# A change to a kernel

A Trainium2 kernel in raw Bass. Each change is traced through the code before it is run; then its result is given, and at the end why.

## The inputs

From the reference program:

~~~python
kernel_name = 'mk_xattn_ffn_d1_seqx_r4_e65c50'
~~~

The reference program's inputs, by name, type and shape:

~~~text
x: float32 [4, 512, 512]
fside_BxS2xS2_0: float32 [4, 512, 512]
ctx_1024: float32 [4, 512, 256]
L0_ffn_router_w: float32 [512, 8]
L0_ffn_gate_proj: float32 [8, 512, 256]
L0_ffn_up_proj: float32 [8, 512, 256]
L0_ffn_down_proj: float32 [8, 256, 512]
~~~

## The kernel

This version passes the check below. Parts that the changes do not touch are left out, as marked.

~~~python
from contextlib import ExitStack
from functools import partial
import concourse.bass as bass
from concourse import mybir
F32 = mybir.dt.float32
F16 = mybir.dt.float16
BF16 = mybir.dt.bfloat16
I32 = mybir.dt.int32
ALU = mybir.AluOpType
ACT = mybir.ActivationFunctionType
AX = mybir.AxisListType
P = 128
LN_EPS = 1e-5
EPS = 1e-6
QMAX = 127.0
ROUND = 12582912.0
X_SCALE = 256.0
# ... lines 18 to 30 stand in the diff
            "scores B", "rows 1", "scores A", "a transposed", "w2 scale row", "w2 transposed", "product 2", "x transposed",
            "w1 transposed", "w1 scale row"]
TWO_AHEAD = {
    "load x", "load w1", "load w2", "load expert 0", "high 0", "low 0", "load expert 1", "high 1", "low 1",
# ... lines 35 to 45 left out
class Signals:
    def __init__(self, nc, ctx):
        self.nc, self.ctx, self.made = nc, ctx, {}
# ... lines 49 to 52 left out
class Ring:
    def __init__(self, psum, filled, taken, batches, order, taker_orders, uses):
        self.psum, self.filled, self.taken, self.batches, self.uses = psum, filled, taken, batches, uses
        self.order = [name for name in order if name in uses]
        assert sum(uses.values()) % 2 == 0
        for other in taker_orders:
            assert [name for name in other if name in uses] == self.order
# ... lines 60 to 71 left out
        n, bank = self.before(stage, u, b)
# ... lines 73 to 75 left out
    def empty(self, eng, stage, u, b):
        n, bank = self.before(stage, u, b)
# ... lines 78 to 81 left out
def upto(b, per_batch, j=None):
    return b * per_batch + (per_batch if j is None else j + 1)
def is_first(b):
    return isinstance(b, int) and b == 0
def block_kernel(nc, x, w1, w2, router_w, gate_w, up_w, down_w, out):
    B, T, D = x.shape
    O1 = w1.shape[1]
    I = w2.shape[2]
    E, _, F = gate_w.shape
    J = T // P
    C = D // P
    IC = I // P
    FC = F // P
    NT = B * J
    N = B * T
    TOPK = 2
    TILES = (N * TOPK + E * (P - 1)) // P
# ... lines 99 to 105 stand in the diff
        def ps(name):
            return ctx.enter_context(nc.psum_tensor(name, [P, 2, 512], F32))
        sem = Signals(nc, ctx)
        gu_hi = sb("gu_hi", [P, E, C, 2 * F], F16)
        gu_lo = sb("gu_lo", [P, E, C, 2 * F], BF16)
# ... lines 111 to 131 stand in the diff
            return t[:, b] if isinstance(b, int) else t[:, bass.ds(b, 1)].squeeze(1)
        def row_of(t, b):
            return t[b] if isinstance(b, int) else t[bass.ds(b, 1)].squeeze(0)
        zeros = sb("zeros", [P, D], F32)
        part1 = ExitStack()
        def tmp(name, shape, dt):
            return part1.enter_context(nc.sbuf_tensor(name, shape, dt))
# ... lines 139 to 146 left out
        av = tmp("av", [P, J, I], F32)
        rows2 = tmp("rows2", [P, 2, I], F32)
        row_w2 = tmp("row_w2", [P, D], F32)
        aqT = tmp("aqT", [P, IC, T], BF16)
# ... lines 151 to 157 stand in the diff
        mv = tmp("mv", [P, 2, J, 2], F32)
        rstd = tmp("rstd", [P, 2, J], F32)
        shift = tmp("shift", [P, 2, J], F32)
        amax = [tmp(f"amax{k}", [P, 2, n], F32) for k, n in ((0, C), (1, IC))]
        ratio = [tmp(f"ratio{k}", [P, n], F32) for k, n in ((0, C), (1, IC))]
        smooth = [tmp(f"smooth{k}", [P, 2, n], F32) for k, n in ((0, C), (1, IC))]
        rmax = tmp("rmax", [P, 2, 2, J], F32)
        scale = tmp("scale", [P, 2, 2, J], F32)
# ... lines 166 to 172 stand in the diff
                       down_w.rearrange("e (c p) d -> e p c d", p=P))
        def staged(m):
            return stage[:, m % 3].rearrange("p (c f) -> p c f", c=C if m % 3 < 2 else FC)
        def parts(b, m):
            e = b * EPB + m // 3
            if m % 3 < 2:
                cols = slice(m % 3 * F, (m % 3 + 1) * F)
# ... lines 180 to 204 left out
        def _(sp):
            sp.dma_start(rw[:], router_w.rearrange("(c p) e -> p c e", p=P)).then_inc(sem("router_in"), 16)
            def load_x(b):
                if not is_first(b):
                    sp.wait_ge(sem("xn_ready"), upto(b, J) - J)
                sp.dma_start(x_in[:], row_of(x_dram, b)).then_inc(sem("x_in"), 16)
            def load_w1(b):
                if not is_first(b):
                    sp.wait_ge(ring_q.filled, ring_q.before("w1 transposed", C - 1, b - 1)[0] + 1)
                sp.dma_start(w1_in[:], row_of(w1_dram, b)).then_inc(sem("w1_in"), 16)
            def load_w2(b):
                if not is_first(b):
                    sp.wait_ge(ring_q.filled, ring_q.before("w2 transposed", IC - 1, b - 1)[0] + 1)
# ... lines 218 to 226 stand in the diff
                    sp.wait_ge(sem("lo_done"), upto(b, PPB, m) - 3)
                sp.dma_start(staged(m), row_of(expert_dram[m % 3], b * EPB + m // 3)).then_inc(sem(f"stage_in{m % 3}"), 16)
# ... lines 229 to 245 stand in the diff
            pool.memset(identf[:], 0.0).then_inc(sem("blank"), 1)
            pool.memset(below[:], 1.0).then_inc(sem("blank"), 1)
            pool.memset(power[:, 0], -0.5).then_inc(sem("constants"), 1)
            pool.memset(power[:, 1], 0.5).then_inc(sem("constants"), 1)
            pool.wait_ge(sem("blank"), 2)
            pool.affine_select(out=identf[:], in_=identf[:], compare_op=ALU.not_equal, fill=1.0, base=0,
                               pattern=[[-1, P]], channel_multiplier=1).then_inc(sem("constants"), 1)
# ... lines 253 to 259 stand in the diff
                hi, lo = parts(b, m)
                pool.wait_ge(sem("hi_done"), upto(b, PPB, m))
                pool.tensor_tensor(lo, staged(m), hi, ALU.subtract).then_inc(sem("lo_done"), 1)
            def root(out_ap, in_ap, which, ready, done, b):
                pool.wait_ge(ready, upto(b, 1))
                pool.tensor_tensor(out_ap, in_ap, power[:, which, 0:in_ap.shape[1]], ALU.pow).then_inc(done, 1)
            def deviation(which, b):
                root(rstd[:, which], mv[:, which, :, 1], 0, sem(f"var{which}"), sem(f"rstd{which}"), b)
            def smoothing_root(which, b):
                root(smooth[which][:, 1], ratio[which][:], 1, sem(f"ratio{which}"), sem(f"root{which}"), b)
            def smooth_w1(b):
                ring_r.emptied(pool, "rows 1", 1, b)
                for j in range(0, J, J // 2):
                    rows = w1_in[:, j:j + J // 2]
                    pool.tensor_tensor(rows, rows, spread(rows1[:, 1], [P, J // 2, D], 1), ALU.mult).then_inc(sem("ws_ready"), 1)
            def smooth_w2(b):
                ring_r.emptied(pool, "rows 2", 1, b)
                pool.tensor_tensor(w2_in[:], w2_in[:], spread(rows2[:, 1], [P, J, I], 1), ALU.mult).then_inc(sem("ds_ready"), 1)
            def residual(b):
                pool.wait_ge(sem("x_again"), 16 * upto(b, 1))
# ... lines 280 to 295 stand in the diff
            def moments(b, which, src, ready, per_batch):
                for j in range(J):
                    if j < per_batch:
                        dve.wait_ge(ready, upto(b, per_batch, j) * (16 if per_batch == 1 else 1))
                    dve.bn_stats(stats[:, which, j], src[:, j]).then_inc(sem(f"stats{which}"), 1)
                dve.wait_ge(sem(f"stats{which}"), upto(b, J))
# ... lines 302 to 317 left out
            def column_max(stage, dst, chunks, b):
                for c in range(chunks):
                    bank = ring_t.empty(dve, stage, c, b)
# ... lines 321 to 356 left out
            def product1(b):
                ring_r.emptied(dve, "w1 scale row", 0, b)
                if not is_first(b):
                    dve.wait_ge(sem("silu_done"), upto(b, 1) - 1)
                for j in range(J):
                    bank = ring_h.empty(dve, "product 1", j, b)
                    dve.scalar_tensor_tensor(out=h[:, j], in0=bank, scalar=scale[:, 0, 0, j:j + 1], in1=rows1[:, 2],
                                             op0=ALU.mult, op1=ALU.mult).then_inc(ring_h.taken, 1)
            def gate_times_up(b):
                dve.wait_ge(sem("silu_done"), upto(b, 1))
                dve.tensor_tensor(av[:], av[:], h[:, :, I:2 * I], ALU.mult).then_inc(sem("a_ready"), 1)
# ... lines 368 to 374 stand in the diff
                    bank = ring_h.empty(dve, "product 2", j, b)
                    dve.scalar_tensor_tensor(out=xn2[:, j], in0=bank, scalar=scale[:, 1, 0, j:j + 1], in1=row_w2[:],
                                             op0=ALU.mult, op1=ALU.mult).then_inc(ring_h.taken, 1)
# ... lines 378 to 394 left out
        def _(act):
            def normalise(b, which, src, dst, done):
                act.wait_ge(sem(f"shift{which}"), upto(b, 1))
                for j in range(J):
                    act.activation(dst[:, j], src[:, j], ACT.Identity, bias=shift[:, which, j:j + 1],
                                   scale=rstd[:, which, j:j + 1]).then_inc(done, 1)
# ... lines 401 to 417 left out
            def scale_up(which, side, t, cuts, done, b):
                for j in range(J):
                    if j % (J // cuts) == 0:
                        act.wait_ge(sem(f"inv{which}{side}"), upto(b, cuts, j * cuts // J))
                    ins = act.activation(t[:, j], t[:, j], ACT.Identity, bias=ROUND, scale=inv[:, which, side, j:j + 1])
                ins.then_inc(done, 1)
            def take_transposed(stage, dst, chunks, product, b):
                if not is_first(b):
                    act.wait_ge(ring_h.filled, ring_h.before(product, J - 1, b - 1)[0] + 1)
                for c in range(chunks):
                    bank = ring_q.empty(act, stage, c, b)
                    act.activation(dst[:, c], bank, ACT.Identity, bias=-ROUND).then_inc(ring_q.taken, 1)
            def high(m, b):
                hi, _ = parts(b, m)
                act.wait_ge(sem(f"stage_in{m % 3}"), 16 * upto(b, EPB, m // 3))
                act.activation(hi, staged(m), ACT.Copy).then_inc(sem("hi_done"), 1)
            def silu(b):
                if not is_first(b):
# ... lines 436 to 446 stand in the diff
                    act.activation(xn2T[:, pair, j], bank, ACT.Copy).then_inc(ring_q.taken, 1)
            def take_scores(stage, pair, b):
                bank = ring_q.empty(act, stage, 0, b)
                tile = b * J + 2 * pair
                dst = scores[:, tile:tile + 2] if isinstance(b, int) else scores[:, bass.ds(tile, 2)]
                act.activation(dst, bank[:, 0:2 * E].rearrange("p (j e) -> p j e", e=E), ACT.Copy,
                               scale=1.0 / X_SCALE).then_inc(ring_q.taken, 1)
            woven(act, ACT_ORDER,
                  {"normalise 1": normalise1, "rows 1": partial(smoothing_rows, "rows 1", (("xs_ready", 2), ("ws_ready", 2)), rows1),
# ... lines 456 to 458 left out
                   "w1 scale row": partial(scale_row, "w1 scale row", "product 1", rows1[:, 2]), "silu": silu,
                   "rows 2": partial(smoothing_rows, "rows 2", (("as_ready", 1), ("ds_ready", 1)), rows2),
                   "a up": partial(scale_up, 1, 0, av, 1, sem("aq_up")), "w2 up": partial(scale_up, 1, 1, w2_in, 1, sem("dq_up")),
# ... lines 462 to 475 stand in the diff
                for c in range(chunks):
                    bank = ring.fill(pe, stage, c, b)
                    for j in range(J):
                        ins = pe.transpose(bank[:, j * P:(j + 1) * P], src[:, j, c * P:(c + 1) * P], identf[:])
                    ins.then_inc(ring.filled, 1)
            def as_row(stage, u, b, columns):
                bank = ring_r.fill(pe, stage, u, b)
                n = columns.shape[1]
                for c in range(n):
                    ins = pe.transpose(bank[:, c * P:(c + 1) * P], columns[:, c:c + 1].to_broadcast([P, P]), identf[:])
# ... lines 486 to 493 left out
            def product(stage, lhs, rhs, sources, b):
                for source in sources:
                    ring_q.emptied(pe, source, lhs.shape[1] - 1, b)
                for j in range(J):
                    bank = ring_h.fill(pe, stage, j, b)
# ... lines 499 to 502 left out
                pe.wait_ge(sem("xn2_ready"), upto(b, J, 2 * pair + 1))
# ... lines 504 to 520 left out
            def loaded(stage, src, chunks, ready):
                def run(b):
                    pe.wait_ge(ready, 16 * upto(b, 1))
                    for c in range(chunks):
                        bank = ring_t.fill(pe, stage, c, b)
                        for j in range(J):
                            ins = pe.transpose(bank[:, j * P:(j + 1) * P], src[:, j, c * P:(c + 1) * P], identf[:])
                        ins.then_inc(ring_t.filled, 1)
                return run
            woven(pe, PE_ORDER,
                  {"w1 columns": loaded("w1 columns", w1_in, C, sem("w1_in")),
# ... lines 532 to 537 left out
                   "w2 columns": loaded("w2 columns", w2_in, IC, sem("w2_in")),
# ... lines 539 to 541 left out
                   "w2 transposed": quantised("w2 transposed", w2_in, IC, sem("dq_up")),
                   "w2 scale row": partial(scale_row, "w2 scale row", 1, 1),
                   "product 2": partial(product, "product 2", aqT, dqT, ("a transposed", "w2 transposed")),
                   "tokens A": partial(tokens, "tokens A", 0), "tokens B": partial(tokens, "tokens B", 1),
# ... lines 546 to 559 stand in the diff
        pick = buf("pick", [P, K, NT])
        chosen = buf("chosen", [P, K, NT, E])
        mask = buf("mask", [P, NT, E], BF16)
        total = buf("total", [P, NT])
        count = buf("count", [P, E])
# ... lines 565 to 570 left out
        slots = buf("slots", [P, K, NT * E])
        tile_of = buf("tile_of", [P, K, NT], F16)
        lane_of = buf("lane_of", [P, K, NT], F16)
# ... lines 574 to 668 stand in the diff
            def then(ins):
                steps[0] += 1
                ins.then_inc(sem("route"), 1)
                dve.wait_ge(sem("route"), steps[0])
            shape = [P, NT, E]
            dve.wait_ge(sem("numbers"), 5)
            then(dve.tensor_reduce(total[:], scores[:], AX.X, ALU.max))
            dve.tensor_tensor(work[:], scores[:], spread(total[:], shape, 2), ALU.subtract).then_inc(sem("shifted"), 1)
# ... lines 677 to 712 left out
            for k in range(K):
                cols = slice(k * NT, (k + 1) * NT)
                dve.tensor_tensor(in_lane[:, :, cols], number[:, :, cols], spread(lane_of[:, k], [P, P, NT], 1), ALU.is_equal)
                then(dve.tensor_tensor(in_tile[:, :, cols], number[:, 0:TILES, cols], per_tile(tile_of, k), ALU.is_equal))
                dve.tensor_tensor(packed[:, 0, :, cols], in_tile[:, :, cols], per_tile(token, k), ALU.mult)
                dve.tensor_tensor(packed[:, 1, :, cols], in_tile[:, :, cols], per_tile(weight_hi, k), ALU.mult)
                dve.tensor_tensor(packed[:, 2, :, cols], in_tile[:, :, cols], per_tile(weight_lo, k), ALU.mult).then_inc(sem("packed"), 1)
# ... lines 720 to 756 stand in the diff
            act.activation(prob[:], work[:], ACT.Exp).then_inc(sem("exp_done"), 1)
            act.wait_ge(sem("exp_done"), 1)
# ... lines 759 to 798 stand in the diff
            rank = bank_r[:, 0, 0:(NT + 1) * E].rearrange("p (t e) -> p t e", e=E)
            pe.matmul(rank[:, 0:1], below[:], mask[:, 0:1], start=True, stop=True)
            for t in range(NT):
                ins = pe.matmul(rank[:, t + 1:], onesb[:], mask[:, t:t + 1].to_broadcast([P, NT - t, E]),
# ... lines 803 to 805 left out
            ins.then_inc(sem("ranked"), 1)
            for n in range(K * NT):
                if n % NT == 0:
                    pe.wait_ge(sem("packed"), n // NT + 1)
# ... lines 810 to 877 stand in the diff
    import concourse.bacc as bacc
    from concourse.bass_utils import run_bass_kernel_spmd
    nc = bacc.Bacc("TRN2", target_bir_lowering=False, num_devices=1)
    arrays, args = {}, []
    for name in _INS:
        a = np.ascontiguousarray(inputs[name])
# ... lines 884 to 890 stand in the diff
~~~

## The check

Each version is built for the chip and then run in the instruction-level simulator with its race detector on. The run must end, and the outputs must be finite and agree with the reference within bounds. A version can fail by a data race, a semaphore race, a deadlock, NaN or inf, wrong values, a read of memory that it has not written, or a refusal by the build. The simulator fills memory that was never written with NaN and refuses most reads of bytes that still belong to an earlier tile.

## Change 1, to the kernel above

~~~diff
--- before.py
+++ after.py
@@ -18,13 +18,13 @@
 A_SCALE = 16.0
 C_SCALE = 1024.0
 SP_ORDER = ["load x", "load expert 0", "load expert 1", "load w1", "store x1", "load expert 2", "load expert 3",
-            "load expert 4", "store halves", "load expert 5", "load x again", "load w2"]
-POOL_ORDER = ["deviation 2", "deviation 1", "low 0", "low 1", "low half", "root 2", "low 2", "root 1", "smooth w2", "low 3",
+            "load expert 4", "store tokens", "load expert 5", "load x again", "load w2"]
+POOL_ORDER = ["deviation 2", "deviation 1", "low 0", "low 1", "root 2", "low 2", "root 1", "smooth w2", "low 3",
               "smooth w1", "low 4", "residual", "low 5"]
 DVE_ORDER = ["moments 2", "moments 1", "shift 2", "product 1", "w2 columns", "gate times up", "shift 1", "a columns",
              "ratio 2", "w1 columns", "smoothing 2", "x columns", "ratio 1", "smooth a", "smoothing 1", "a scales",
              "smooth x", "w2 scales", "x scales", "w1 scales", "product 2"]
-ACT_ORDER = ["high 0", "high 1", "normalise 2", "silu", "high half", "tokens B", "normalise 1", "high 2", "tokens A",
+ACT_ORDER = ["high 0", "high 1", "normalise 2", "silu", "tokens B", "normalise 1", "high 2", "tokens A",
              "rows 2", "high 3", "rows 1", "a up", "high 4", "scores B", "high 5", "scores A", "w2 up", "a transposed",
              "w2 scale row", "w2 transposed", "x up", "w1 up", "x transposed", "w1 transposed", "w1 scale row"]
 PE_ORDER = ["product 1", "w2 columns", "tokens B", "a columns", "tokens A", "w1 columns", "x columns", "rows 2",
@@ -99,7 +99,7 @@
     EPB = E // B
     PPB = 3 * EPB
     assert TILES % 2 == 1 and O1 == T == D and 2 * I == O1 and C * F == FC * D
-    halves_dram = nc.dram_tensor("token_halves", (N + P, 2 * D), F16).ap()
+    tokens_dram = nc.dram_tensor("tokens", (N + P, D), F32).ap()
     with ExitStack() as ctx:
         def sb(name, shape, dt):
             return ctx.enter_context(nc.sbuf_tensor(name, shape, dt))
@@ -111,21 +111,21 @@
         dn_hi = sb("dn_hi", [P, E, FC, D], F16)
         dn_lo = sb("dn_lo", [P, E, FC, D], BF16)
         identf = sb("identf", [P, P], F32)
-        identh = sb("identh", [P, P], F16)
         below = sb("below", [P, P], BF16)
         onesb = sb("onesb", [P, P], BF16)
         power = sb("power", [P, 2, C], F32)
         rw = sb("rw", [P, C, E], F32)
         scores = sb("scores", [P, NT, E], F32)
         gather_at = sb("gather_at", [P, TILES], I32)
+        scatter_at = sb("scatter_at", [P, TILES], I32)
         slot_weight = sb("slot_weight", [P, TILES], F32)
-        gu_at = sb("gu_at", [P, TILES], I32)
-        dn_at = sb("dn_at", [P, TILES], I32)
+        expert_at = sb("expert_at", [P, TILES], I32)
+        scatter_after = sb("scatter_after", [P, TILES], I32)
         bank_t, bank_r, bank_q, bank_h = ps("bank_t"), ps("bank_r"), ps("bank_q"), ps("bank_h")
-        hold_p = sb("hold_p", [P, 1], F32)
+        hold_p = sb("hold_p", [P, TILES], F32)
         hold_v = sb("hold_v", [P, 1], F32)
-        def hold(pool):
-            pool.tensor_tensor(hold_p[:], identf[:, 0:1], identf[:, 0:1], ALU.add)
+        def hold(pool, i):
+            pool.tensor_tensor(hold_p[:, i:i + 1], identf[:, 0:1], identf[:, 0:1], ALU.add)
         def spread(ap, shape, axis):
             return ap.unsqueeze(axis).to_broadcast(shape)
         def at(t, b):
@@ -151,7 +151,6 @@
         dqT = tmp("dqT", [P, IC, D], BF16)
         x1 = tmp("x1", [P, J, D], F32)
         xn2 = tmp("xn2", [P, J, D], F32)
-        halves = tmp("halves", [P, J, 2, D], F16)
         xn2T = tmp("xn2T", [P, 2, 2, D], F32)
         stage = tmp("stage", [P, 3, C * F], F32)
         stats = tmp("stats", [P, 2, J, 6], F32)
@@ -166,7 +165,7 @@
         inv = tmp("inv", [P, 2, 2, J], F32)
         x_dram = x.rearrange("b (p j) d -> b p j d", j=J)
         out_dram = out[0:N].rearrange("(b p j) d -> b p j d", b=B, j=J)
-        halves_out = halves_dram[0:N].rearrange("(b p j) d -> b p (j d)", b=B, j=J)
+        tokens_out = tokens_dram[0:N].rearrange("(b p j) d -> b p j d", b=B, j=J)
         w1_dram = w1.rearrange("b (j p) d -> b p j d", p=P)
         w2_dram = w2.rearrange("b (j p) i -> b p j i", p=P)
         expert_dram = (gate_w.rearrange("e (c p) f -> e p c f", p=P), up_w.rearrange("e (c p) f -> e p c f", p=P),
@@ -218,9 +217,7 @@
                 sp.dma_start(w2_in[:], row_of(w2_dram, b)).then_inc(sem("w2_in"), 16)
             def load_x_again(b):
                 if not is_first(b):
-                    stored = 16 * (upto(b, 1) - 1)
-                    sp.wait_ge(sem("x1_stored"), stored)
-                    sp.wait_ge(sem("halves_stored"), stored)
+                    sp.wait_ge(sem("x1_stored"), 16 * (upto(b, 1) - 1))
                 sp.dma_start(x1[:], row_of(x_dram, b)).then_inc(sem("x_again"), 16)
             def load_expert(m, b):
                 if not (is_first(b) and m < 3):
@@ -229,17 +226,15 @@
             def store_x1(b):
                 sp.wait_ge(sem("x1_ready"), upto(b, J))
                 sp.dma_start(row_of(out_dram, b), x1[:]).then_inc(sem("x1_stored"), 16)
-            def store_halves(b):
-                sp.wait_ge(sem("hi_half"), upto(b, 1))
-                sp.wait_ge(sem("lo_half"), upto(b, 1))
-                sp.dma_start(row_of(halves_out, b), halves[:].rearrange("p j k d -> p (j k d)")).then_inc(sem("halves_stored"), 16)
+            def store_tokens(b):
+                sp.wait_ge(sem("xn2_ready"), upto(b, J))
+                sp.dma_start(row_of(tokens_out, b), xn2[:]).then_inc(sem("tokens_stored"), 16)
             woven(sp, SP_ORDER,
                   {"load x": load_x, "load w1": load_w1, "load w2": load_w2, "load x again": load_x_again,
-                   "store x1": store_x1, "store halves": store_halves,
+                   "store x1": store_x1, "store tokens": store_tokens,
                    **{f"load expert {m}": partial(load_expert, m) for m in range(PPB)}})
             sp.wait_ge(sem("zeroed"), 1)
-            sp.dma_start(out[N:N + P], zeros[:]).then_inc(sem("pad_stored"), 16)
-            sp.dma_start(halves_dram[N:N + P], zeros[:].bitcast(F16)).then_inc(sem("pad_stored"), 16)
+            sp.dma_start(tokens_dram[N:N + P], zeros[:]).then_inc(sem("pad_stored"), 16)
             sp.wait_ge(sem("router_in"), 16)
         @block.gpsimd
         def _(pool):
@@ -253,7 +248,6 @@
             pool.affine_select(out=below[:], in_=below[:], compare_op=ALU.is_gt, fill=0.0, base=0,
                                pattern=[[1, P]], channel_multiplier=-1).then_inc(sem("constants"), 1)
             pool.wait_ge(sem("constants"), 4)
-            pool.tensor_copy(identh[:], identf[:]).then_inc(sem("idents"), 1)
             pool.memset(onesb[:], 1.0).then_inc(sem("constants"), 1)
             pool.memset(zeros[:], 0.0).then_inc(sem("zeroed"), 1)
             def low(m, b):
@@ -280,16 +274,10 @@
                 for j in range(J):
                     ring_h.emptied(pool, "product 2", j, b)
                     pool.tensor_tensor(x1[:, j], x1[:, j], xn2[:, j], ALU.add).then_inc(sem("x1_ready"), 1)
-            def low_half(b):
-                pool.wait_ge(sem("xn2_ready"), upto(b, J))
-                pool.wait_ge(sem("hi_half"), upto(b, 1))
-                if not is_first(b):
-                    pool.wait_ge(sem("halves_stored"), 16 * (upto(b, 1) - 1))
-                pool.tensor_tensor(halves[:, :, 1], xn2[:], halves[:, :, 0], ALU.subtract).then_inc(sem("lo_half"), 1)
             woven(pool, POOL_ORDER,
                   {"deviation 1": partial(deviation, 0), "root 1": partial(smoothing_root, 0), "smooth w1": smooth_w1,
                    "root 2": partial(smoothing_root, 1), "smooth w2": smooth_w2, "residual": residual,
-                   "deviation 2": partial(deviation, 1), "low half": low_half,
+                   "deviation 2": partial(deviation, 1),
                    **{f"low {m}": partial(low, m) for m in range(PPB)}})
         @block.vector
         def _(dve):
@@ -368,7 +356,7 @@
             def product2(b):
                 ring_r.emptied(dve, "w2 scale row", 0, b)
                 if not is_first(b):
-                    dve.wait_ge(sem("lo_half"), upto(b, 1) - 1)
+                    dve.wait_ge(sem("tokens_stored"), 16 * (upto(b, 1) - 1))
                     ring_q.emptied(dve, "tokens A", 1, b - 1)
                     ring_q.emptied(dve, "tokens B", 1, b - 1)
                 for j in range(J):
@@ -436,11 +424,6 @@
                     act.wait_ge(ring_q.filled, ring_q.before("a transposed", IC - 1, b - 1)[0] + 1)
                 ring_h.emptied(act, "product 1", J - 1, b)
                 act.activation(av[:], h[:, :, 0:I], ACT.Silu).then_inc(sem("silu_done"), 1)
-            def high_half(b):
-                act.wait_ge(sem("xn2_ready"), upto(b, J))
-                if not is_first(b):
-                    act.wait_ge(sem("halves_stored"), 16 * (upto(b, 1) - 1))
-                act.activation(halves[:, :, 0], xn2[:], ACT.Copy).then_inc(sem("hi_half"), 1)
             def take_tokens(stage, pair, b):
                 for j in range(2):
                     bank = ring_q.empty(act, stage, j, b)
@@ -462,14 +445,13 @@
                    "a transposed": partial(take_transposed, "a transposed", aqT, IC, "product 2"),
                    "w2 transposed": partial(take_transposed, "w2 transposed", dqT, IC, "product 2"),
                    "w2 scale row": partial(scale_row, "w2 scale row", "product 2", row_w2[:]),
-                   "normalise 2": lambda b: normalise(b, 1, x1, xn2, sem("xn2_ready")), "high half": high_half,
+                   "normalise 2": lambda b: normalise(b, 1, x1, xn2, sem("xn2_ready")),
                    "tokens A": partial(take_tokens, "tokens A", 0), "tokens B": partial(take_tokens, "tokens B", 1),
                    "scores A": partial(take_scores, "scores A", 0), "scores B": partial(take_scores, "scores B", 1),
                    **{f"high {m}": partial(high, m) for m in range(PPB)}})
         @block.tensor
         def _(pe):
             pe.wait_ge(sem("constants"), 4)
-            pe.wait_ge(sem("idents"), 1)
             pe.wait_ge(sem("router_in"), 16)
             def transposed(ring, stage, src, chunks, ready, per_batch, b):
                 pe.wait_ge(ready, upto(b, per_batch))
@@ -546,14 +528,14 @@
                    "scores A": partial(router, "scores A", 0, "tokens A"), "scores B": partial(router, "scores B", 1, "tokens B")})
         part1.close()
         K = TOPK
+        XG = 4
         def buf(name, shape, dt=F32):
             return ctx.enter_context(nc.sbuf_tensor(name, shape, dt))
-        number = buf("number", [P, P, K * NT], F16)
         tile_number = buf("tile_number", [P, TILES])
         no_later = buf("no_later", [P, E, E])
         preference = buf("preference", [P, E])
         token = buf("token", [P, K, NT], F16)
-        pad_row = buf("pad_row", [P, 1])
+        pad_row = buf("pad_row", [P, TILES])
         prob = buf("prob", [P, NT, E])
         work = buf("work", [P, NT, E])
         best = buf("best", [P, K, NT])
@@ -574,95 +556,68 @@
         weight = buf("weight", [P, K, NT])
         weight_hi = buf("weight_hi", [P, K, NT], F16)
         weight_lo = buf("weight_lo", [P, K, NT], F16)
-        in_lane = buf("in_lane", [P, P, K * NT], F16)
-        in_tile = buf("in_tile", [P, TILES, K * NT], F16)
-        packed = buf("packed", [P, 3, TILES, K * NT], F16)
         expert_of = buf("expert_of", [P, TILES])
         ended = buf("ended", [P, TILES, E])
         unused = buf("unused", [P, TILES])
+        row_of_slot = buf("row_of_slot", [P, TILES])
         table = buf("table", [P, 3 * TILES])
-        gather_idx = [buf(f"gather_idx{k}", [P, 1], I32) for k in range(2)]
-        scatter_idx = [buf(f"scatter_idx{k}", [P, 1], I32) for k in range(2)]
-        xg = [buf(f"xg{k}", [P, 2 * D], F16) for k in range(2)]
+        earlier = buf("earlier", [P, TILES, E])
+        first_tile = buf("first_tile", [P, TILES])
+        xg = buf("xg", [P, XG, D])
         xT = [buf(f"xT{k}", [P, 2, C, P], F16) for k in range(2)]
         gated = [buf(f"gated{k}", [P, F]) for k in range(2)]
-        act_hl = [buf(f"act_hl{k}", [P, 2, F], F16) for k in range(2)]
         aT = [buf(f"aT{k}", [P, 2, FC, P], F16) for k in range(2)]
-        y = [buf(f"y{k}", [P, D]) for k in range(2)]
+        with ExitStack() as sorting:
+            number = sorting.enter_context(nc.sbuf_tensor("number", [P, P, K * NT], F16))
+            in_lane = sorting.enter_context(nc.sbuf_tensor("in_lane", [P, P, K * NT], F16))
+            in_tile = sorting.enter_context(nc.sbuf_tensor("in_tile", [P, TILES, K * NT], F16))
+            packed = sorting.enter_context(nc.sbuf_tensor("packed", [P, 3, TILES, K * NT], F16))
+        y = buf("y", [P, TILES, D])
         bank_x, bank_gu, bank_a, bank_y = bank_t, bank_r, bank_q, bank_h
         gu_hi_at, gu_lo_at = (t[:].rearrange("p e c f -> p (e c f)") for t in (gu_hi, gu_lo))
         dn_hi_at, dn_lo_at = (t[:].rearrange("p e c d -> p (e c d)") for t in (dn_hi, dn_lo))
-        LAST = TILES - 1
-        class Tile:
-            def __init__(self, m, k):
-                self.parity, self.half, self.i = k % 2, m + k // 2, 2 * m + k
-                self.number = self.i if isinstance(self.i, int) else None
-            def column(self, t):
-                return t[:, self.i:self.i + 1] if self.number is not None else t[:, bass.ds(self.i, 1)]
-        def over_tiles(eng, step):
-            for k in range(3):
-                step(0, k)
-            with eng.Fori(1, (TILES - 3) // 2) as m:
-                step(m, 1)
-                step(m, 2)
-            step(0, TILES - 2)
-            step(0, TILES - 1)
         block = ctx.enter_context(nc.Block())
         @block.gpsimd
         def _(pool):
             def iota(t, pattern, base, step):
                 pool.iota(t, pattern, base=base, channel_multiplier=step,
                           allow_small_or_imprecise_dtypes=True).then_inc(sem("numbers"), 1)
+            pool.dma_start(out[N + TILES * P:N + TILES * P + P], zeros[:]).then_inc(sem("added"), 16)
             iota(preference[:], [[-1, E]], E, 0)
             iota(token[:].rearrange("p k (b j) -> p k b j", b=B), [[0, K], [T, B], [1, J]], 1, J)
-            iota(pad_row[:], [[0, 1]], N + 1, 1)
+            iota(pad_row[:], [[P, TILES]], N + 1, 1)
             iota(tile_number[:], [[1, TILES]], 0, 0)
             pool.memset(no_later[:], 1.0).then_inc(sem("ones_made"), 1)
             pool.wait_ge(sem("ones_made"), 1)
             pool.affine_select(out=no_later[:], in_=no_later[:], compare_op=ALU.is_ge, fill=0.0, base=0,
                                pattern=[[1, E], [-1, E]], channel_multiplier=0).then_inc(sem("numbers"), 1)
             iota(number[:], [[1, P], [0, K * NT]], 0, 0)
-            def gather(m, k):
-                t = Tile(m, k)
-                if not (t.number is not None and t.number < 2):
-                    pool.wait_ge(sem("x_filled"), t.i - 1)
-                pool.tensor_copy(gather_idx[t.parity][:], t.column(gather_at)).then_inc(sem("gather_idx"), 1)
-                pool.wait_ge(sem("gather_idx"), t.i + 1)
-                hold(pool)
-                pool.indirect_dma_start(out=xg[t.parity][:], out_offset=None, in_=halves_dram,
-                                        in_offset=bass.IndirectOffsetOnAxis(ap=gather_idx[t.parity][:, 0:1], axis=0)
-                                        ).then_inc(sem(f"gathered{t.parity}"), 16)
-            def scatter(m, k):
-                t = Tile(m, k)
-                pool.tensor_copy(scatter_idx[t.parity][:], t.column(gather_at)).then_inc(sem("scatter_idx"), 1)
-                pool.wait_ge(sem("scatter_idx"), t.i + 1)
-                pool.wait_ge(sem("y_taken"), t.i + 1)
-                if t.number != 0:
-                    pool.wait_ge(sem("added"), 16 * t.i)
-                hold(pool)
-                pool.indirect_dma_start(out=out, out_offset=bass.IndirectOffsetOnAxis(ap=scatter_idx[t.parity][:, 0:1], axis=0),
-                                        in_=y[t.parity][:], in_offset=None, compute_op=ALU.add).then_inc(sem("added"), 16)
+            def gather(i):
+                if i >= XG:
+                    pool.wait_ge(sem("x_filled"), i - XG + 1)
+                pool.indirect_dma_start(out=xg[:, i % XG], out_offset=None, in_=tokens_dram,
+                                        in_offset=bass.IndirectOffsetOnAxis(ap=gather_at[:, i:i + 1], axis=0)
+                                        ).then_inc(sem(f"gathered{i % XG}"), 16)
+            def scatter(i):
+                before = pool.value_load(scatter_after[0:1, i:i + 1], min_val=16, max_val=16 * (TILES + 1))
+                pool.wait_ge(sem("added"), before)
+                hold(pool, i)
+                pool.wait_ge(sem("y_taken"), i + 1)
+                pool.indirect_dma_start(out=out, out_offset=bass.IndirectOffsetOnAxis(ap=scatter_at[:, i:i + 1], axis=0),
+                                        in_=y[:, i], in_offset=None, compute_op=ALU.add).then_inc(sem("added"), 16)
             pool.wait_ge(sem("gather_ready"), 1)
-            pool.wait_ge(sem("pad_stored"), 32)
+            pool.wait_ge(sem("pad_stored"), 16)
+            pool.wait_ge(sem("tokens_stored"), 16 * B)
+            for i in range(XG):
+                gather(i)
             pool.wait_ge(sem("x1_stored"), 16 * B)
-            pool.wait_ge(sem("halves_stored"), 16 * B)
-            for k in range(3):
-                gather(0, k)
-            def step(m, k):
-                t = Tile(m, k)
-                if t.number is None or t.number + 3 < TILES:
-                    gather(m, k + 3)
-                if t.number != 0:
-                    scatter(m, k - 1)
-            for k in range(3):
-                step(0, k)
-            with pool.Fori(1, (TILES - 5) // 2) as m:
-                step(m, 1)
-                step(m, 2)
-            for k in range(TILES - 4, TILES):
-                step(0, k)
-            scatter(0, LAST)
-            pool.wait_ge(sem("added"), 16 * TILES)
+            pool.wait_ge(sem("scatter_ready"), 1)
+            pool.wait_ge(sem("scatter_after"), 1)
+            for i in range(TILES):
+                if i + XG < TILES:
+                    gather(i + XG)
+                scatter(i)
+            pool.wait_ge(sem("added"), 16 * (TILES + 1))
         @block.vector
         def _(dve):
             steps = [0]
@@ -720,37 +675,42 @@
             then(dve.tensor_tensor(ended[:], spread(ends[:], [P, TILES, E], 1), spread(tile_number[:], [P, TILES, E], 2), ALU.is_le))
             then(dve.tensor_reduce(expert_of[:], ended[:], AX.X, ALU.add))
             then(dve.tensor_scalar(expert_of[:], expert_of[:], float(E - 1), None, ALU.min))
-            dve.tensor_scalar(gu_at[:], expert_of[:], float(C * 2 * F), None, ALU.mult).then_inc(sem("experts_known"), 1)
-            dve.tensor_scalar(dn_at[:], expert_of[:], float(FC * D), None, ALU.mult).then_inc(sem("experts_known"), 1)
+            dve.tensor_copy(expert_at[:], expert_of[:]).then_inc(sem("experts_known"), 1)
+            then(dve.tensor_tensor(earlier[:], ended[:], spread(count[:], [P, TILES, E], 1), ALU.mult))
+            then(dve.tensor_reduce(first_tile[:], earlier[:], AX.X, ALU.add))
+            dve.tensor_scalar(scatter_after[:], first_tile[:], 16.0, 16.0, ALU.mult, ALU.add).then_inc(sem("scatter_after"), 1)
             dve.wait_ge(sem("sorted"), 1)
             then(dve.tensor_copy(table[:], bank_y[:, 0, 0:3 * TILES]))
-            then(dve.tensor_scalar(unused[:], table[:, 0:TILES], 0.0, pad_row[:, 0:1], ALU.is_equal, ALU.mult))
-            dve.scalar_tensor_tensor(out=gather_at[:], in0=table[:, 0:TILES], scalar=-1.0, in1=unused[:], op0=ALU.add,
-                                     op1=ALU.add).then_inc(sem("gather_ready"), 1)
+            then(dve.scalar_tensor_tensor(out=unused[:], in0=table[:, 0:TILES], scalar=0.0, in1=pad_row[:], op0=ALU.is_equal, op1=ALU.mult))
+            then(dve.scalar_tensor_tensor(out=row_of_slot[:], in0=table[:, 0:TILES], scalar=-1.0, in1=unused[:], op0=ALU.add, op1=ALU.add))
+            dve.tensor_scalar(gather_at[:], row_of_slot[:], float(N), None, ALU.min).then_inc(sem("gather_ready"), 1)
+            dve.tensor_copy(scatter_at[:], row_of_slot[:]).then_inc(sem("scatter_ready"), 1)
             then(dve.tensor_tensor(slot_weight[:], table[:, TILES:2 * TILES], table[:, 2 * TILES:], ALU.add))
             dve.tensor_scalar(slot_weight[:], slot_weight[:], 1.0 / (C_SCALE * A_SCALE), None, ALU.mult).then_inc(sem("weights_ready"), 1)
-            def take_x(m, k):
-                t = Tile(m, k)
-                dve.wait_ge(sem("x_filled"), t.i + 1)
-                if not (t.number is not None and t.number < 2):
-                    dve.wait_ge(sem("gu_filled"), t.i - 1)
-                dve.tensor_copy(xT[t.parity][:].rearrange("p h c t -> p (h c t)"),
-                                bank_x[:, t.parity].bitcast(F16)).then_inc(sem("x_taken"), 1)
-            def activate(m, k):
-                t = Tile(m, k)
-                dve.wait_ge(sem("gated"), t.i + 1)
-                dve.scalar_tensor_tensor(out=gated[t.parity][:], in0=bank_gu[:, t.parity, F:2 * F], scalar=A_SCALE / X_SCALE,
-                                         in1=gated[t.parity][:], op0=ALU.mult, op1=ALU.mult).then_inc(sem("gu_taken"), 1)
-                dve.wait_ge(sem("act_hi"), t.i + 1)
-                dve.tensor_tensor(act_hl[t.parity][:, 1], gated[t.parity][:], act_hl[t.parity][:, 0],
-                                  ALU.subtract).then_inc(sem("act_lo"), 1)
-            def step(m, k):
-                t = Tile(m, k)
-                if t.number is None or t.number < LAST:
-                    take_x(m, k + 1)
-                activate(m, k)
-            take_x(0, 0)
-            over_tiles(dve, step)
+            def x_low(i):
+                dve.wait_ge(sem("x_high"), i + 1)
+                if i >= 2:
+                    dve.wait_ge(sem("gu_filled"), i - 1)
+                dve.tensor_tensor(xT[i % 2][:, 1].rearrange("p c t -> p (c t)"), bank_x[:, i % 2],
+                                  xT[i % 2][:, 0].rearrange("p c t -> p (c t)"), ALU.subtract).then_inc(sem("x_low"), 1)
+            def a_low(i):
+                dve.wait_ge(sem("a_high"), i + 1)
+                if i >= 2:
+                    dve.wait_ge(sem("y_filled"), i - 1)
+                dve.tensor_tensor(aT[i % 2][:, 1].rearrange("p c t -> p (c t)"), bank_a[:, i % 2, 0:F],
+                                  aT[i % 2][:, 0].rearrange("p c t -> p (c t)"), ALU.subtract).then_inc(sem("a_low"), 1)
+            def up_times_gate(i):
+                dve.wait_ge(sem("gate_done"), i + 1)
+                dve.scalar_tensor_tensor(out=gated[i % 2][:], in0=bank_gu[:, i % 2, F:2 * F], scalar=A_SCALE / X_SCALE,
+                                         in1=gated[i % 2][:], op0=ALU.mult, op1=ALU.mult).then_inc(sem("gu_taken"), 1)
+            x_low(0)
+            for i in range(TILES):
+                if i + 1 < TILES:
+                    x_low(i + 1)
+                if i >= 1:
+                    a_low(i - 1)
+                up_times_gate(i)
+            a_low(TILES - 1)
         @block.scalar
         def _(act):
             act.wait_ge(sem("shifted"), 1)
@@ -759,40 +719,36 @@
             act.activation(gated[0][:, 0:1], identf[:, 0:1], ACT.Silu).then_inc(sem("warmed"), 1)
             act.wait_ge(sem("warmed"), 1)
             act.wait_ge(sem("weights_ready"), 1)
-            def gate(m, k):
-                t = Tile(m, k)
-                act.wait_ge(sem("gu_filled"), t.i + 1)
-                if not (t.number is not None and t.number < 2):
-                    act.wait_ge(sem("act_lo"), t.i - 1)
-                act.activation(gated[t.parity][:], bank_gu[:, t.parity, 0:F], ACT.Silu, scale=1.0 / X_SCALE).then_inc(sem("gated"), 1)
-                act.wait_ge(sem("gu_taken"), t.i + 1)
-                if not (t.number is not None and t.number < 2):
-                    act.wait_ge(sem("a_filled"), t.i - 1)
-                act.activation(act_hl[t.parity][:, 0], gated[t.parity][:], ACT.Copy).then_inc(sem("act_hi"), 1)
-            def take_a(m, k):
-                t = Tile(m, k)
-                act.wait_ge(sem("a_filled"), t.i + 1)
-                if not (t.number is not None and t.number < 2):
-                    act.wait_ge(sem("y_filled"), t.i - 1)
-                act.activation(aT[t.parity][:].rearrange("p h c t -> p (h c t)"),
-                               bank_a[:, t.parity, 0:FC * P].bitcast(F16), ACT.Copy).then_inc(sem("a_taken"), 1)
-            def take_y(m, k):
-                t = Tile(m, k)
-                act.wait_ge(sem("y_filled"), t.i + 1)
-                if not (t.number is not None and t.number < 2):
-                    act.wait_ge(sem("added"), 16 * (t.i - 1))
-                act.activation(y[t.parity][:], bank_y[:, t.parity], ACT.Identity,
-                               scale=t.column(slot_weight)).then_inc(sem("y_taken"), 1)
-            def step(m, k):
-                t = Tile(m, k)
-                if t.number != 0:
-                    take_a(m, k - 1)
-                gate(m, k)
-                if t.number != 0:
-                    take_y(m, k - 1)
-            over_tiles(act, step)
-            take_a(0, LAST)
-            take_y(0, LAST)
+            def x_high(i):
+                act.wait_ge(sem("x_filled"), i + 1)
+                if i >= 2:
+                    act.wait_ge(sem("gu_filled"), i - 1)
+                act.activation(xT[i % 2][:, 0].rearrange("p c t -> p (c t)"), bank_x[:, i % 2], ACT.Copy).then_inc(sem("x_high"), 1)
+            def gate(i):
+                act.wait_ge(sem("gu_filled"), i + 1)
+                if i >= 2:
+                    act.wait_ge(sem("a_filled"), i - 1)
+                act.activation(gated[i % 2][:], bank_gu[:, i % 2, 0:F], ACT.Silu, scale=1.0 / X_SCALE).then_inc(sem("gate_done"), 1)
+            def a_high(i):
+                act.wait_ge(sem("a_filled"), i + 1)
+                if i >= 2:
+                    act.wait_ge(sem("y_filled"), i - 1)
+                act.activation(aT[i % 2][:, 0].rearrange("p c t -> p (c t)"), bank_a[:, i % 2, 0:F], ACT.Copy).then_inc(sem("a_high"), 1)
+            def take_y(i):
+                act.wait_ge(sem("y_filled"), i + 1)
+                act.activation(y[:, i], bank_y[:, i % 2], ACT.Identity, scale=slot_weight[:, i:i + 1]).then_inc(sem("y_taken"), 1)
+            x_high(0)
+            for i in range(TILES):
+                if i >= 2:
+                    take_y(i - 2)
+                if i + 1 < TILES:
+                    x_high(i + 1)
+                if i >= 1:
+                    a_high(i - 1)
+                gate(i)
+            take_y(TILES - 2)
+            a_high(TILES - 1)
+            take_y(TILES - 1)
         @block.tensor
         def _(pe):
             pe.wait_ge(sem("mask_ready"), 1)
@@ -810,68 +766,61 @@
                 ins = pe.matmul(bank_y[:, 0, 0:3 * TILES], in_lane[:, :, n], packed[:, :, :, n],
                                 start=(n == 0), stop=(n == K * NT - 1))
             ins.then_inc(sem("sorted"), 1)
-            pe.wait_ge(sem("experts_known"), 2)
-            pe.wait_ge(sem("weights_ready"), 1)
-            def transpose_x(m, k):
-                t = Tile(m, k)
-                pe.wait_ge(sem(f"gathered{t.parity}"), 16 * (t.half + 1))
-                if not (t.number is not None and t.number < 2):
-                    pe.wait_ge(sem("x_taken"), t.i - 1)
-                bank = bank_x[:, t.parity].bitcast(F16)
-                for n in range(2 * C):
-                    ins = pe.transpose(bank[:, n * P:(n + 1) * P], xg[t.parity][:, n * P:(n + 1) * P], identh[:])
+            pe.wait_ge(sem("experts_known"), 1)
+            def transpose_x(i):
+                pe.wait_ge(sem(f"gathered{i % XG}"), 16 * (i // XG + 1))
+                if i >= 2:
+                    pe.wait_ge(sem("x_low"), i - 1)
+                for c in range(C):
+                    ins = pe.transpose(bank_x[:, i % 2, c * P:(c + 1) * P], xg[:, i % XG, c * P:(c + 1) * P], identf[:])
                 ins.then_inc(sem("x_filled"), 1)
-            def gate_up(m, k, offset, chunks):
-                t = Tile(m, k)
+            def gate_up(i, expert, chunks):
                 if chunks[0] == 0:
-                    pe.wait_ge(sem("x_taken"), t.i + 1)
-                    if not (t.number is not None and t.number < 2):
-                        pe.wait_ge(sem("gu_taken"), t.i - 1)
+                    pe.wait_ge(sem("x_low"), i + 1)
+                    if i >= 2:
+                        pe.wait_ge(sem("gu_taken"), i - 1)
                 for c in chunks:
-                    cols = bass.ds(offset + c * 2 * F, 2 * F)
-                    for n, (lhs, rhs) in enumerate(((0, gu_hi_at), (0, gu_lo_at), (1, gu_hi_at))):
-                        ins = pe.matmul(bank_gu[:, t.parity], xT[t.parity][:, lhs, c], rhs[:, cols],
+                    cols = bass.ds(expert * (C * 2 * F) + c * 2 * F, 2 * F)
+                    for n, (part, rhs) in enumerate(((0, gu_hi_at), (0, gu_lo_at), (1, gu_hi_at))):
+                        ins = pe.matmul(bank_gu[:, i % 2], xT[i % 2][:, part, c], rhs[:, cols],
                                         start=(c == 0 and n == 0), stop=(c == C - 1 and n == 2))
                 if chunks[-1] == C - 1:
                     ins.then_inc(sem("gu_filled"), 1)
-            def transpose_a(m, k):
-                t = Tile(m, k)
-                pe.wait_ge(sem("act_lo"), t.i + 1)
-                if not (t.number is not None and t.number < 2):
-                    pe.wait_ge(sem("a_taken"), t.i - 1)
-                bank = bank_a[:, t.parity].bitcast(F16)
-                for n in range(2 * FC):
-                    ins = pe.transpose(bank[:, n * P:(n + 1) * P], act_hl[t.parity][:, n // FC, n % FC * P:(n % FC + 1) * P], identh[:])
+            def transpose_a(i):
+                pe.wait_ge(sem("gu_taken"), i + 1)
+                if i >= 2:
+                    pe.wait_ge(sem("a_low"), i - 1)
+                for c in range(FC):
+                    ins = pe.transpose(bank_a[:, i % 2, c * P:(c + 1) * P], gated[i % 2][:, c * P:(c + 1) * P], identf[:])
                 ins.then_inc(sem("a_filled"), 1)
-            def down(m, k, offset):
-                t = Tile(m, k)
-                pe.wait_ge(sem("a_taken"), t.i + 1)
-                if not (t.number is not None and t.number < 2):
-                    pe.wait_ge(sem("y_taken"), t.i - 1)
+            def down(i, expert):
+                pe.wait_ge(sem("a_low"), i + 1)
+                if i >= 2:
+                    pe.wait_ge(sem("y_taken"), i - 1)
                 for c in range(FC):
-                    cols = bass.ds(offset + c * D, D)
-                    for n, (lhs, rhs) in enumerate(((0, dn_hi_at), (0, dn_lo_at), (1, dn_hi_at))):
-                        ins = pe.matmul(bank_y[:, t.parity], aT[t.parity][:, lhs, c], rhs[:, cols],
+                    cols = bass.ds(expert * (FC * D) + c * D, D)
+                    for n, (part, rhs) in enumerate(((0, dn_hi_at), (0, dn_lo_at), (1, dn_hi_at))):
+                        ins = pe.matmul(bank_y[:, i % 2], aT[i % 2][:, part, c], rhs[:, cols],
                                         start=(c == 0 and n == 0), stop=(c == FC - 1 and n == 2))
                 ins.then_inc(sem("y_filled"), 1)
-            def down_at(m, k):
-                return pe.value_load(Tile(m, k).column(dn_at)[0:1], min_val=0, max_val=(E - 1) * FC * D)
-            def step(m, k):
-                t = Tile(m, k)
-                if t.number is None or t.number < LAST:
-                    transpose_x(m, k + 1)
-                offset = pe.value_load(t.column(gu_at)[0:1], min_val=0, max_val=(E - 1) * C * 2 * F)
-                gate_up(m, k, offset, range(0, C // 2))
-                if t.number != 0:
-                    down_offset = down_at(m, k - 1)
-                    transpose_a(m, k - 1)
-                gate_up(m, k, offset, range(C // 2, C))
-                if t.number != 0:
-                    down(m, k - 1, down_offset)
-            transpose_x(0, 0)
-            over_tiles(pe, step)
-            transpose_a(0, LAST)
-            down(0, LAST, down_at(0, LAST))
+            def expert_of_tile(i):
+                return pe.value_load(expert_at[0:1, i:i + 1], min_val=0, max_val=E - 1)
+            expert, next_expert, last_expert = expert_of_tile(0), None, None
+            transpose_x(0)
+            for i in range(TILES):
+                if i + 1 < TILES:
+                    transpose_x(i + 1)
+                gate_up(i, expert, range(0, C // 2))
+                if i >= 1:
+                    transpose_a(i - 1)
+                gate_up(i, expert, range(C // 2, C))
+                if i + 1 < TILES:
+                    next_expert = expert_of_tile(i + 1)
+                if i >= 1:
+                    down(i - 1, last_expert)
+                last_expert, expert = expert, next_expert
+            transpose_a(TILES - 1)
+            down(TILES - 1, last_expert)
 _INS = ["x", "fside_BxS2xS2_0", "ctx_1024", "L0_ffn_router_w", "L0_ffn_gate_proj", "L0_ffn_up_proj", "L0_ffn_down_proj"]
 def kernel(**inputs):
     import numpy as np
@@ -884,7 +833,9 @@
         arrays[f"in_{name}"] = a
         args.append(nc.dram_tensor(f"in_{name}", a.shape, mybir.dt.from_np(a.dtype), kind="ExternalInput").ap())
     B, T, D = arrays["in_x"].shape
-    args.append(nc.dram_tensor("out", (B * T + P, D), F32, kind="ExternalOutput").ap())
+    E = arrays["in_L0_ffn_router_w"].shape[1]
+    tiles = (B * T * 2 + E * (P - 1)) // P
+    args.append(nc.dram_tensor("out", (B * T + (tiles + 1) * P, D), F32, kind="ExternalOutput").ap())
     block_kernel(nc, *args)
     result = run_bass_kernel_spmd(nc, [arrays], core_ids=[0]).results[0]["out"]
     return result[:B * T].reshape(B, T, D)
~~~

### Trace

1. The diff, hunk by hunk.
 - Orders: "store halves" becomes "store tokens"; "low half" and "high half" go.
 - DRAM: `token_halves` F16 becomes `tokens` `(N + P, D)` F32.
 - Residents: `identh` goes; `scatter_at`, `expert_at`, `scatter_after` come; `hold_p` gets one column per tile.
 - Part 1: `halves` and its semaphores go; `tokens_stored` comes; `load_x_again` loses a wait; `product2` waits `tokens_stored`.
 - The zero store to `out[N:N + P]` goes; the pad store goes to `tokens_dram` only.
 - Part 2 buffers: `xg` has four slots, `y` has TILES slots, and the four sorting buffers are opened and closed before `y`.
 - Pool: a zero DMA to `out[N + TILES * P:...]` increments `added`; gathers run four ahead; scatters wait on a loaded value.
 - DVE, ACT, PE: unrolled loops; F32 transposes, with the high/low split made after the transpose.
 - Host: `out` gets `(tiles + 1) * P` extra rows.

2. Shapes. PPB is 6 from "low 5", so EPB is 2 and E is 2B. The 512-column banks fit D = T = 512, F = 256, C = 4, FC = 2, J = 4. B = 4 is an inference: E = 8, N = 2048, TILES = (4096 + 1016) // 128 = 39, odd as asserted.

3. Space, since `y` is large. Experts: 32768 + 32768 + 16384 + 16384 = 98304 B. Other visible residents: identf 512, below and onesb 512, power 32, rw 128, scores 512, seven arrays near 156 B (1092), zeros 2048, about 4840. `y` is 39 * 2048 = 79872. `xg` 8192, `xT` 4096, `gated` 2048, `aT` 2048 make 16384. Visible small routing buffers are about 8700. The sum is near 208100 B against about 212992 B usable. Lines 565-570 hold further small buffers, so the sum does not close exactly, but roughly 4.8 KB remains for them. No refusal is shown.

4. Does `y` overwrite sorting data too early? `number`, `in_lane`, `in_tile` and `packed` share bytes with `y`. Their last readers are DVE products ending in `packed`, and the PE matmuls ending in `sorted`. ACT writes `y[:, 0]` after `wait_ge(sem("y_filled"), 1)`, and `down(0)` follows those matmuls on PE. This closes for the sort. As to part-1 stores in flight, the sort region lies lower than an estimate of the start of `x1`, since 16 KiB of `xg` to `aT` plus routing buffers precede 26 KB of sorting; the hidden tmp lines prevent an exact address. Later `y` columns follow gathers issued after `tokens_stored` and, from gather 4 on, `x1_stored`.

5. Is x1 safe in `load_x_again` without `halves_stored`? `normalise 2` reads x1. SP runs "store tokens" earlier in its order, and `sp.wait_ge(sem("xn2_ready"), upto(b, J))` there covers all four reads. `x1_stored` covers the store. Closed. `product2` overwrites xn2 after `tokens_stored` of the previous batch and both token transposes; closed.

6. SP progress: before "store tokens" stand experts 2, 3 and 4, needing lows of three earlier parts; "low 0" and "low 1" are early on Pool and no longer sit beside "low half". No cycle appears.

7. Part 2 pipeline. Trip 0: PE transposes 0 and 1, ACT does `x_high(0)` and `x_high(1)`, DVE `x_low(0)` and `x_low(1)`, PE `gate_up(0)`, ACT `gate(0)`, DVE `up_times_gate(0)`. Trip 5: `take_y(3)` needs `down(3)` from PE trip 4; `x_high(6)` needs transpose 6 and `gu_filled` 5; `a_high(4)` needs `transpose_a(4)`, which needs `gu_taken` 5 from DVE trip 4; `a_low(4)` needs `y_filled` 3, from PE trip 3. Last: `take_y(37)`, `a_high(38)`, `a_low(38)`, `down(38)`, `take_y(38)`. All producers precede.

8. PSUM hazards. ACT reads `bank_x[i % 2]` before `x_high`; DVE waits for it, then reads; PE rewrites after `x_low` i-1. `bank_a` likewise through `a_low`. `bank_gu` is rewritten after `gu_taken`, and `gate_done` orders ACT before DVE. `bank_y` 0 still holds the table: `down(0)` waits `a_low`, which DVE issues after copying `table`. Each DVE op has one PSUM input. Closed.

9. Gathers. Gather 4 waits `x_filled` 1; slot 0 is then free, and the semaphore has one DMA in flight. Gather i+4 is issued before scatter i, while y_taken of tile i needs transposes only through i+2. No deadlock. Indices are capped at N, and row N is zeroed by `tokens_dram[N:N + P]` with `pad_stored`.

10. Scatter order. Scatter 0 waits 16: only the zero DMA can supply it. If a second expert starts at tile 3, scatter 3 waits 64 with exactly four DMAs issued, so all must land. Scatter 4 also waits 64, already met. The Trainium skill warns that a shared semaphore can be filled by a later DMA, but at each expert boundary nothing later is issued. Within one expert token rows are distinct, provided `count` is in tiles, whose making is in left-out lines; `ends` being compared with `tile_number` suggests tile units. Pad rows: `pad_row` is N + 1 + 128i + p, less one, so rows are unique to each slot. Closed for overlap if indices are examined by value.

11. Who writes those pad rows before a scatter? The scatter has `compute_op=ALU.add`, and the Trainium skill's DMA engine page says that an accumulate reads its destination and writes it later. Old pad slots hit N to N+127, which `sp.dma_start(out[N:N + P], zeros[:])` filled; that line is gone. The new zero DMA starts at N + TILES * P = 7040. The last pad row is 2048 + 38 * 128 + 127 = 7039. The zeroed rows and the accumulated rows do not meet.

12. Are pad slots certain? 4096 assignments against 39 * 128 = 4992 slots leave 896 pad slots on any routing. Each accumulates onto a row between 2048 and 7039 that the kernel never wrote. The weighted value is 0, but zero added to a NaN fill remains NaN. The host slice `result[:B * T]` hides these rows from the returned array, so the question is the read itself. Whether an ExternalOutput arrives prefilled with zeros is not shown; the fill rule says unwritten memory holds NaN.

13. Remaining: `value_load` bounds are 16 to 640 and 0 to 7, both kept; `scatter_after` is written before its wait. F32 transposes use F32 `identf`. These close.

14. Ranking. The accumulate onto never-written pad rows of `out` is met on every schedule, in the first tile that has pad slots, unless the output tensor is prefilled. Behind it stands the possible objection to concurrent scatter-adds, which distinct rows answer. The forecast is a read of unwritten memory, with real doubt about the output buffer's initial contents.

Verdict before the run: it reads memory that it has not written, or goes out of bounds (chance of passing: 45 in 100).

### Result

The version passed the check. It also gave the right result on a Trainium2 chip.

## Why change 1 passed

A near version failed with a data race:

~~~text
RaceCondition: Single-core race (core 0)
READ(out) without proper synchronization with prior op WRITE(out) that updates added to 608, but this READ only waited on added >= 592. Both are SDMA packets (numbered per (queue, engine) ring, over the whole run, in the order their producers registered them): prior is packet #76 on SWDGE queue 0 (qPoolDynamic) engine 0; current is packet #77 on SWDGE queue 0 (qPoolDynamic) engine 0: same ring (engine 0), but no packet from #76 up to (not including) #77 carries DMB, and a bit on the later packet itself orders nothing before it. Remedy: DMB on the earlier packet (or one between them) if the pro [cut]
[cut]
~~~

From that version to this one (the hunks that bear on the fault; 3 others are left out):

~~~diff
--- before.py
+++ after.py
@@ -535,5 +536,5 @@
         preference = buf("preference", [P, E])
         token = buf("token", [P, K, NT], F16)
-        pad_row = buf("pad_row", [P, 1])
+        pad_row = buf("pad_row", [P, TILES])
         prob = buf("prob", [P, NT, E])
         work = buf("work", [P, NT, E])
@@ -581,8 +583,8 @@
                 pool.iota(t, pattern, base=base, channel_multiplier=step,
                           allow_small_or_imprecise_dtypes=True).then_inc(sem("numbers"), 1)
-            pool.dma_start(out[N:N + P], zeros[:]).then_inc(sem("added"), 16)
+            pool.dma_start(out[N + TILES * P:N + TILES * P + P], zeros[:]).then_inc(sem("added"), 16)
             iota(preference[:], [[-1, E]], E, 0)
             iota(token[:].rearrange("p k (b j) -> p k b j", b=B), [[0, K], [T, B], [1, J]], 1, J)
-            iota(pad_row[:], [[0, 1]], N + 1, 1)
+            iota(pad_row[:], [[P, TILES]], N + 1, 1)
             iota(tile_number[:], [[1, TILES]], 0, 0)
             pool.memset(no_later[:], 1.0).then_inc(sem("ones_made"), 1)
@@ -602,5 +604,5 @@
                 hold(pool, i)
                 pool.wait_ge(sem("y_taken"), i + 1)
-                pool.indirect_dma_start(out=out, out_offset=bass.IndirectOffsetOnAxis(ap=gather_at[:, i:i + 1], axis=0),
+                pool.indirect_dma_start(out=out, out_offset=bass.IndirectOffsetOnAxis(ap=scatter_at[:, i:i + 1], axis=0),
                                         in_=y[:, i], in_offset=None, compute_op=ALU.add).then_inc(sem("added"), 16)
             pool.wait_ge(sem("gather_ready"), 1)
@@ -679,7 +682,8 @@
             dve.wait_ge(sem("sorted"), 1)
             then(dve.tensor_copy(table[:], bank_y[:, 0, 0:3 * TILES]))
-            then(dve.tensor_scalar(unused[:], table[:, 0:TILES], 0.0, pad_row[:, 0:1], ALU.is_equal, ALU.mult))
-            dve.scalar_tensor_tensor(out=gather_at[:], in0=table[:, 0:TILES], scalar=-1.0, in1=unused[:], op0=ALU.add,
-                                     op1=ALU.add).then_inc(sem("gather_ready"), 1)
+            then(dve.scalar_tensor_tensor(out=unused[:], in0=table[:, 0:TILES], scalar=0.0, in1=pad_row[:], op0=ALU.is_equal, op1=ALU.mult))
+            then(dve.scalar_tensor_tensor(out=row_of_slot[:], in0=table[:, 0:TILES], scalar=-1.0, in1=unused[:], op0=ALU.add, op1=ALU.add))
+            dve.tensor_scalar(gather_at[:], row_of_slot[:], float(N), None, ALU.min).then_inc(sem("gather_ready"), 1)
+            dve.tensor_copy(scatter_at[:], row_of_slot[:]).then_inc(sem("scatter_ready"), 1)
             then(dve.tensor_tensor(slot_weight[:], table[:, TILES:2 * TILES], table[:, 2 * TILES:], ALU.add))
             dve.tensor_scalar(slot_weight[:], slot_weight[:], 1.0 / (C_SCALE * A_SCALE), None, ALU.mult).then_inc(sem("weights_ready"), 1)
@@ -830,5 +834,7 @@
         args.append(nc.dram_tensor(f"in_{name}", a.shape, mybir.dt.from_np(a.dtype), kind="ExternalInput").ap())
     B, T, D = arrays["in_x"].shape
-    args.append(nc.dram_tensor("out", (B * T + P, D), F32, kind="ExternalOutput").ap())
+    E = arrays["in_L0_ffn_router_w"].shape[1]
+    tiles = (B * T * 2 + E * (P - 1)) // P
+    args.append(nc.dram_tensor("out", (B * T + (tiles + 1) * P, D), F32, kind="ExternalOutput").ap())
     block_kernel(nc, *args)
     result = run_bass_kernel_spmd(nc, [arrays], core_ids=[0]).results[0]["out"]
~~~

The easiest break is the scatter order. Each `compute_op=ALU.add` DMA is ordered after the writes of the scatters before its `first_tile` by `pool.wait_ge(sem("added"), before)`, where `before` is 16 × (`first_tile` + 1). Among scatters with equal `first_tile`, this wait therefore does not order a later one's read after an earlier one's write, and neighbouring ones must name different rows.

Real tokens do so within one expert. The near version sent every pad slot to row N + p through `pad_row` `[P, 1]` and scattered with `gather_at`. Its message says the prior WRITE raises `added` to 608 (38 DMAs, so the zero DMA and scatters 0 to 36), while the READ waited for only 592, so its `first_tile` is 36. The pair is likely scatters 36 and 37, both empty trailing tiles: inside one expert every tile but the last is full, so an earlier tile would have no pad rows. TILES = 39 remains an inference.

`iota(pad_row[:], [[P, TILES]], N + 1, 1)` now gives tile i rows N + 128i + p, `scatter_at` carries them, and `out` is enlarged. Gathers still read zeros through `float(N), None, ALU.min`.

The deciding rule, from the DMA engine page of the Trainium skill and the message: an accumulate reads, then writes, its destination, and one ring does not order a later one's read after an earlier one's write. The chip result was also right.

The trace in hindsight. Steps 12 and 14 went wrong. Step 11 matched the zero DMA at `out[N + TILES * P:N + TILES * P + P]` with the pad rows and correctly found no overlap (7040 against 7039); steps 12 and 14 then assumed an accumulate onto unwritten `ExternalOutput` rows must fail. Step 12 itself noted that their initial contents were not shown. The run shows the check accepts it; why is not shown. The return `result[:B * T]` drops those rows, and no token row depends on them, so the values asked for could not suffer.

Step 10 had the real risk and its closing line, unique rows per slot, but never examined empty tiles past the last expert, where equal `first_tile` and shared pad rows would collide.

Step 3 counted seven arrays of 156 B; six are printed (`hold_p` included), making 936 B. Its figure of about 8700 B for the visible routing buffers is also high: at B = 4 the printed ones sum to 8316 B. Step 5 relies on how `woven` shifts batches, which is left out.

To carry over. When scatter-adds are allowed to overlap, list every set of DMAs left unordered (here, those with the same wait value), empty trailing tiles included, and check that their destination rows, pad rows too, are all different. Rows that are discarded need a separate question from rows that are returned.
